# Start-up ordering for the pre-incremented semaphores of the projection-and-gate phase

A Trainium2 kernel in raw Bass, reviewed for correctness before it was run.

## The reference

~~~python
import numpy as np
import jax
import jax.numpy as jnp
def _softmax(x, axis=-1):
    return jax.nn.softmax(x, axis=axis)
def _gelu(x):
    return jax.nn.gelu(x, approximate=True)
def _silu(x):
    return jax.nn.silu(x)
def _sigmoid(x):
    return jax.nn.sigmoid(x)
def _layernorm(x, axis=-1, eps=1e-05):
    m = jnp.mean(x, axis=axis, keepdims=True)
    v = jnp.var(x, axis=axis, keepdims=True)
    return (x - m) / jnp.sqrt(v + eps)
def _scatter_add(tgt, idx, src, axis=0):
    return tgt.at[idx].add(src)
def _segment_sum(src, seg, n):
    return jax.ops.segment_sum(src, seg, n)
kernel_name = 'mk_seq_postln_d1_jaxref_r4_920df3'
def setup_inputs(seed: int=0):
    np.random.seed(seed)
    _w = jnp.asarray
    def _L0_attn_setup():
        import jax, jax.numpy as jnp
        import numpy as np
        B, T, C, H = (2, 512, 256, 16)
        HS = C // H
        def _rope_cos_sin(t, hs):
            pos = jnp.arange(t, dtype=jnp.float32)[:, None]
            i = jnp.arange(1, hs // 2 + 1, dtype=jnp.float32)[None]
            theta = 1.0 / 10000.0 ** (2.0 * (i - 1.0) / hs)
            ang = pos * theta
            return (jnp.cos(ang), jnp.sin(ang))
        def _apply_rope(u, cos, sin):
            u2 = u.reshape(*u.shape[:-1], HS // 2, 2)
            x0, x1 = (u2[..., 0], u2[..., 1])
            c = cos[None, None]
            s = sin[None, None]
            r0 = x0 * c - x1 * s
            r1 = x0 * s + x1 * c
            return jnp.stack([r0, r1], axis=-1).reshape(u.shape)
        key = jax.random.key(seed)
        ks = jax.random.split(key, 5)
        return {'x': jax.random.normal(ks[0], (B, T, C), dtype=jnp.float32), 'W_qkv': jax.random.normal(ks[1], (C, 3 * C), dtype=jnp.float32) * 0.02, 'b_qkv': jax.random.normal(ks[2], (3 * C,), dtype=jnp.float32) * 0.02, 'W_proj': jax.random.normal(ks[3], (C, C), dtype=jnp.float32) * 0.02, 'b_proj': jax.random.normal(ks[4], (C,), dtype=jnp.float32) * 0.02}
    _L0_attn_in = _L0_attn_setup()
    def _L0_ffn_setup():
        import jax, jax.numpy as jnp
        import numpy as np
        B, S, D = (4, 512, 256)
        E = 8
        DFF = 1024
        CAP_FACTOR = 1.25
        key = jax.random.key(seed)
        ks = jax.random.split(key, 4)
        std_gate = float(np.sqrt(0.1 / D))
        inputs = jax.random.normal(ks[0], (B, S, D), dtype=jnp.float32)
        gate_w = jax.random.normal(ks[1], (E, D), dtype=jnp.float32) * std_gate
        w1 = jax.random.normal(ks[2], (E, D, DFF), dtype=jnp.float32) * (1.0 / np.sqrt(D))
        b1 = jnp.zeros((E, DFF), dtype=jnp.float32)
        w2 = jax.random.normal(ks[3], (E, DFF, D), dtype=jnp.float32) * (1.0 / np.sqrt(DFF))
        b2 = jnp.zeros((E, D), dtype=jnp.float32)
        return {'inputs': inputs, 'gate_w': gate_w, 'w1': w1, 'b1': b1, 'w2': w2, 'b2': b2}
    _L0_ffn_in = _L0_ffn_setup()
    _d = {'L0_attn_x': _L0_attn_in['x'], 'L0_attn_W_qkv': _L0_attn_in['W_qkv'], 'L0_attn_b_qkv': _L0_attn_in['b_qkv'], 'L0_attn_W_proj': _L0_attn_in['W_proj'], 'L0_attn_b_proj': _L0_attn_in['b_proj'], 'L0_ffn_gate_w': _L0_ffn_in['gate_w'], 'L0_ffn_w1': _L0_ffn_in['w1'], 'L0_ffn_b1': _L0_ffn_in['b1'], 'L0_ffn_w2': _L0_ffn_in['w2'], 'L0_ffn_b2': _L0_ffn_in['b2']}
    _x0 = _d['L0_attn_x']
    _d['L0_attn_x'] = jax.random.normal(jax.random.fold_in(jax.random.key(seed), 1), (2, 2048, 256), dtype=_x0.dtype)
    del _x0
    return _d
def reference(L0_attn_x, L0_attn_W_qkv, L0_attn_b_qkv, L0_attn_W_proj, L0_attn_b_proj, L0_ffn_gate_w, L0_ffn_w1, L0_ffn_b1, L0_ffn_w2, L0_ffn_b2):
    def _L0_attn_ref(x, W_qkv, b_qkv, W_proj, b_proj):
        import jax, jax.numpy as jnp
        import numpy as np
        B, T, C, H = (2, 512, 256, 16)
        HS = C // H
        def _rope_cos_sin(t, hs):
            pos = jnp.arange(t, dtype=jnp.float32)[:, None]
            i = jnp.arange(1, hs // 2 + 1, dtype=jnp.float32)[None]
            theta = 1.0 / 10000.0 ** (2.0 * (i - 1.0) / hs)
            ang = pos * theta
            return (jnp.cos(ang), jnp.sin(ang))
        def _apply_rope(u, cos, sin):
            u2 = u.reshape(*u.shape[:-1], HS // 2, 2)
            x0, x1 = (u2[..., 0], u2[..., 1])
            c = cos[None, None]
            s = sin[None, None]
            r0 = x0 * c - x1 * s
            r1 = x0 * s + x1 * c
            return jnp.stack([r0, r1], axis=-1).reshape(u.shape)
        b, t, c = x.shape
        qkv = x @ W_qkv + b_qkv
        qkv = qkv.reshape(b, t, H, 3 * HS).transpose(0, 2, 1, 3)
        q, k, v = jnp.split(qkv, 3, axis=-1)
        cos, sin = _rope_cos_sin(t, HS)
        q = _apply_rope(q, cos, sin)
        k = _apply_rope(k, cos, sin)
        att = jnp.einsum('bhqd,bhkd->bhqk', q, k) / jnp.sqrt(jnp.float32(HS))
        causal = jnp.tril(jnp.ones((t, t), dtype=bool))[None, None]
        att = jnp.where(causal, att, jnp.float32(-1000000000.0))
        att = jax.nn.softmax(att, axis=-1)
        y = jnp.einsum('bhqk,bhkd->bhqd', att, v)
        y = y.transpose(0, 2, 1, 3).reshape(b, t, c)
        return y @ W_proj + b_proj
    def _L0_ffn_ref(inputs, gate_w, w1, b1, w2, b2):
        import jax, jax.numpy as jnp
        import numpy as np
        B, S, D = (4, 512, 256)
        E = 8
        DFF = 1024
        CAP_FACTOR = 1.25
        d_model = inputs.shape[-1]
        tokens = inputs.reshape(-1, d_model)
        T = tokens.shape[0]
        num_experts = gate_w.shape[0]
        capacity = int(np.ceil(CAP_FACTOR * T / num_experts))
        logits = jnp.einsum('td,ed->te', tokens.astype(jnp.float32), gate_w)
        probs = jax.nn.softmax(logits, axis=-1)
        expert_idx = jnp.argmax(probs, axis=-1)
        mask = jax.nn.one_hot(expert_idx, num_experts, dtype=jnp.float32)
        ranks = jnp.cumsum(mask, axis=0) - 1.0
        keep = (ranks < capacity) * mask
        pos = ranks.astype(jnp.int32)
        sec_mask = jax.nn.one_hot(pos, capacity, dtype=jnp.float32) * keep[:, :, None]
        combine_weights = probs[:, :, None] * sec_mask
        dispatch = jnp.einsum('tec,td->ecd', sec_mask, tokens)
        h = jax.nn.relu(jnp.einsum('ecd,edh->ech', dispatch, w1) + b1[:, None, :])
        expert_out = jnp.einsum('ech,ehd->ecd', h, w2) + b2[:, None, :]
        ans = jnp.einsum('tec,ecd->td', combine_weights, expert_out)
        return ans.reshape(inputs.shape)
    x = L0_attn_x
    x = _layernorm(x + _L0_attn_ref(x, L0_attn_W_qkv, L0_attn_b_qkv, L0_attn_W_proj, L0_attn_b_proj), axis=-1)
    x = _layernorm(x + _L0_ffn_ref(x, L0_ffn_gate_w, L0_ffn_w1, L0_ffn_b1, L0_ffn_w2, L0_ffn_b2), axis=-1)
    return x
_drawn_inputs = setup_inputs
def setup_inputs(seed=0):
    import zlib
    import numpy as np
    out = dict(_drawn_inputs(seed))
    spreads = {'L0_ffn_b1': (0.0, 0.569), 'L0_ffn_b2': (0.0, 0.406)}
    factors = {'L0_attn_W_qkv': 6.14, 'L0_attn_b_qkv': 4.281, 'L0_attn_W_proj': 3.342}
    for name, (base, spread) in spreads.items():
        noise = np.random.default_rng([zlib.crc32(name.encode()), seed]).standard_normal(out[name].shape)
        drawn = base * np.exp(spread * noise) if base else spread * noise
        out[name] = jnp.asarray(drawn.astype(out[name].dtype))
    for name, factor in factors.items():
        out[name] = (out[name] * factor).astype(out[name].dtype)
    return out
~~~

## The kernel before

This version failed with a semaphore race:

~~~text
SemaphoreRace: DVE (I-14908) increments semaphore 166:y_ready from 2 to 3 and is not ordered after PE (I-14066)'s wait for it >= 2, which can be met by SP (I-13991) (incremented it to 1) and also by this update: on hardware the wait may pass after either.
~~~

Parts that the change does not touch are left out, as marked.

~~~python
import math
from contextlib import ExitStack
import numpy as np
import concourse.bass as bass
from concourse import mybir
F32 = mybir.dt.float32
BF16 = mybir.dt.bfloat16
F32R = mybir.dt.float32r
U32 = mybir.dt.uint32
ALU = mybir.AluOpType
ACT = mybir.ActivationFunctionType
AX = mybir.AxisListType
P = 128
B, T, C, H = 2, 2048, 256, 16
HS = C // H
KT = C // P
E, DFF = 8, 1024
CAP = math.ceil(1.25 * B * T / E)
CHUNK = 512
NCH = T // CHUNK
TPC = CHUNK // P
QKG = 2 * C // P
SCALE = 1.0 / math.sqrt(HS)
EPS = 1e-5
TERMS = [(0, 0), (0, 1), (1, 0), (1, 1), (0, 2), (2, 0)]
NTERM = len(TERMS)
SROWS = NTERM * HS
NPIECE = 3
KROWS = SROWS + NPIECE
HPU = 4
NG = H // HPU
UNITS = B * NG
VW = HS + 1
OW = P // HPU
LOWEST = -3.0e38
def in_register(engine, value):
    return value if isinstance(value, int) else engine.to_reg(value)
ORDER = range(NCH - 1, -1, -1)
STEPS = [(c, kb, max(0, kb * P - c * CHUNK)) for c in ORDER for kb in range(TPC * (c + 1))]
NSTEP = len(STEPS)
LAST = [max(n for n, s in enumerate(STEPS) if s[0] == c) for c in range(NCH)]
DIAG = [n for n, (c, kb, _) in enumerate(STEPS) if kb >= TPC * c]
NQT = T // P
NPROB = 4
LAG = 2
# ... lines 46 to 63 left out
ITEMS, FOLD_AFTER, TURN_AT = max_items()
NRING = len(ITEMS)
NMAXROW = HPU * TPC
assert NRING % 3 == 0
LEAD = TURN_AT[NCH - 1] + 10
# ... lines 69 to 82 left out
PLAN = max_plan()
class GateTensors:
    def __init__(self, nc, kept):
        def sb(name, shape, dt=F32):
            return kept.enter_context(nc.sbuf_tensor(name, shape, dt, side="right"))
# ... lines 88 to 102 left out
def project_and_attend(nc, x, wqk, wv, bqk, rope_cos, rope_sin, ident, store_d, load_d, causal, o_d, no_rows,
                       slots_d, kept, gate_srcs, gate_loaded):
    with ExitStack() as ctx:
        def sb(name, shape, dt=F32, own=ctx):
            return own.enter_context(nc.sbuf_tensor(name, shape, dt))
        def ps(name, shape, dt=F32, own=ctx):
            return own.enter_context(nc.psum_tensor(name, shape, dt))
        def sem(name):
            return ctx.enter_context(nc.semaphore(name))
# ... lines 112 to 167 left out
        CHUNKS = B * NCH
        PIECE_DMAS = 16 * NPIECE * QKG
# ... lines 170 to 185 left out
        N_LOAD = 2 * NTERM
        MAX_DMAS = 16 * NPIECE
        MAX_PRIMED = [1 + MAX_DMAS] + [1] * (NCH - 1)
        N_CUT = NPIECE + 1
        block = ctx.enter_context(nc.Block())
        @block.sync
        def _(sp):
# ... lines 193 to 208 left out
            for semaphore in (o_copied, *o_stored, pair_read):
                sp.sem_inc(semaphore, 1)
            sp.sem_inc(pv_done, NPROB)
            for c in range(NCH):
                sp.sem_inc(max_loaded[c], MAX_PRIMED[c])
            sp.dma_start(id_s[:], ident).then_inc(id_loaded, 16)
            load_x(0)
# ... lines 216 to 641 left out
                                        pattern=[[0, HPU], [1, P]], channel_multiplier=-1).then_inc(masked, 1)
            for m in range(LEAD):
                if isinstance(ITEMS[m], int):
                    cut_maxima(ITEMS[m], 0, m)
            for u in range(0, UNITS):
                for n, (first, stop) in enumerate(PLAN):
                    if n in DIAG:
                        mask(u, n)
                    for m in range(first, stop):
                        v, k = u + m // NRING, m % NRING
                        if isinstance(ITEMS[k], int) and (v < UNITS or k == TURN_AT[0]):
                            cut_maxima(ITEMS[k], v, k if v < UNITS else 0)
        return held
RW = C + 4
PROB, TOKEN = C, C + 1
NOWHERE = 1.0e6
TILES = B * T // P
NBLK = CAP // P
FT = DFF // P
assert CAP == NBLK * P
def project_and_gate(nc, x, o_d, held, gate_loaded, ident, slots_d, out_d, w_whole, w_first):
    with ExitStack() as ctx:
        def sb(name, shape, dt=F32):
            return ctx.enter_context(nc.sbuf_tensor(name, shape, dt))
        def ps(name, shape, dt=F32):
            return ctx.enter_context(nc.psum_tensor(name, shape, dt))
        def sem(name):
            return ctx.enter_context(nc.semaphore(name))
        wproj_s, bproj_s, bv_s, gate_s, id_s = held.wproj_s, held.bproj_s, held.bv_s, held.gate_s, held.id_s
        before_s, ones_s, prefer_s = held.before_s, held.ones_s, held.prefer_s
        slot_base_s, token_s, o_s, x_s = held.slot_base_s, held.token_s, held.o_s, held.x_s
        bias_s = sb("bias_s", [P, C])
        eps_s = sb("eps_s", [P, 1])
        primer = sb("p3_primer", [2, P])
        count_s = sb("count_s", [P, E])
        xb = [sb(f"xb{i}", [P, TPC, C]) for i in range(2)]
        rden = [sb(f"rden{i}", [P, H]) for i in range(2)]
        y_s = [sb(f"y_s{i}", [P, H, HS]) for i in range(2)]
        yT = [sb(f"yT{i}", [P, KT, P]) for i in range(2)]
        res = [sb(f"res{i}", [P, TPC, C]) for i in range(2)]
        stats = [sb(f"stats{i}", [P, 6]) for i in range(2)]
        mv = [sb(f"mv{i}", [P, TPC, 2]) for i in range(2)]
        std = [sb(f"std{i}", [P, TPC]) for i in range(2)]
        rstd = [sb(f"rstd{i}", [P, TPC]) for i in range(2)]
        var1 = [sb(f"var1_{i}", [P, TPC]) for i in range(2)]
        var2 = [sb(f"var2_{i}", [P, TPC]) for i in range(2)]
        std2 = [sb(f"std2_{i}", [P, TPC]) for i in range(2)]
        rstd2 = [sb(f"rstd2_{i}", [P, TPC]) for i in range(2)]
        rows = [sb(f"rows{i}", [P, TPC, RW]) for i in range(2)]
        plain = [sb(f"plain{i}", [P, TPC, C]) for i in range(2)]
        x1T = sb("x1T", [P, KT, CHUNK])
        top = sb("top", [P, TPC])
        shifted = sb("shifted", [P, TPC, E])
        wanted = sb("wanted", [P, TPC, E])
        best = sb("best", [P, TPC])
        onehot = sb("onehot", [P, TPC, E], BF16)
        expd = sb("expd", [P, TPC, E])
        total = sb("total", [P, TPC])
        rank_all = sb("rank_all", [P, TPC, E])
        rank_own = sb("rank_own", [P, TPC, E])
        rank = sb("rank", [P, TPC])
        base_own = sb("base_own", [P, TPC, E])
        slot0 = sb("slot0", [P, TPC])
        dropped = sb("dropped", [P, TPC])
        slot1 = sb("slot1", [P, TPC])
        slot = [sb(f"slot_index{i}", [P, TPC], U32) for i in range(2)]
        psA = [ps(f"psA{i}", [P, CHUNK]) for i in range(2)]
        psB = ps("psB", [P, KT, P])
        psC = [ps(f"psC{i}", [P, CHUNK]) for i in range(2)]
        psD = ps("psD", [P, KT, CHUNK])
        psL = ps("psL", [P, CHUNK])
        logits = psL[:, 0:TPC * E].rearrange("p (t e) -> p t e", e=E)
        ranks = psL[:, 64:64 + TPC * E].rearrange("p (t e) -> p t e", e=E)
        counts = psL[:, 128:128 + E]
        w_loaded, loaded = gate_loaded
        w_first_loaded = sem("w_first_loaded")
        set_up = sem("set_up")
        v_bias_projected = sem("v_bias_projected")
        bias_ready = sem("bias_ready")
        o_turned = sem("o_turned")
        y_ready = sem("y_ready")
        y_turned = sem("y_turned")
        yT_ready = sem("yT_ready")
        projected = sem("projected")
        xb_ready = sem("xb_ready")
        res_ready = sem("res_ready")
        den_ready = sem("den_ready")
        stat_ready = sem("stat_ready")
        mv_ready = sem("mv_ready")
        std_ready = sem("std_ready")
        rstd_ready = sem("rstd_ready")
        var_step = sem("var_step")
        std2_ready = sem("std2_ready")
        rstd2_ready = sem("rstd2_ready")
        rows_ready = sem("rows_ready")
        plain_ready = sem("plain_ready")
        plain_stored = [sem(f"plain_stored{i}") for i in range(2)]
        x1_turned = sem("x1_turned")
        x1T_ready = sem("x1T_ready")
        logits_ready = sem("logits_ready")
        gate_step = sem("gate_step")
        shifted_ready = sem("shifted_ready")
        exp_ready = sem("exp_ready")
        onehot_ready = sem("onehot_ready")
        ranks_ready = sem("ranks_ready")
        slots_ready = sem("slots_ready")
        rows_sent = [sem(f"rows_sent{i}") for i in range(2)]
        NC3 = B * NCH
        n_w = 11
        N_GATE = 15
        primed = (plain_ready, *plain_stored, res_ready, slots_ready, yT_ready, y_ready)
        block = ctx.enter_context(nc.Block())
        @block.sync
        def _(sp):
            for semaphore in primed:
                sp.sem_inc(semaphore, 1)
            def load(n, i):
                sp.dma_start(o_s[i][:], o_d[n]).then_inc(loaded[i], 16)
                sp.dma_start(x_s[i][:], x[n]).then_inc(loaded[i], 16)
            def load_two_ahead(n, i):
                turned, summed = in_register(sp, TPC * (n + 1)), in_register(sp, n + 1)
                sp.wait_ge(w_loaded, 16 * (n_w - 1))
                sp.wait_ge(o_turned, turned)
                sp.wait_ge(xb_ready, summed)
                load(n + 2, i)
            def store(n, i):
                done = in_register(sp, 1 + TPC * (n + 1))
                sp.wait_ge(w_loaded, 16 * (n_w - 1))
                sp.wait_ge(plain_ready, done)
                sp.dma_start(out_d[n], plain[i][:]).then_inc(plain_stored[i], 16)
            load_two_ahead(0, 0)
            for k in range(0, NC3 // 2 - 2):
                for i in (1, 0):
                    n = 2 * k + 2 - i
                    load_two_ahead(n, i)
                    store(n - 1, 1 - i)
            load_two_ahead(NC3 - 3, 1)
            for dst, src in zip(w_whole, w_first):
                sp.dma_start(dst[:], src).then_inc(w_first_loaded, 16)
            for n in range(NC3 - 4, NC3):
                store(n, n % 2)
            for i in range(2):
                sp.wait_ge(plain_stored[i], 1 + 16 * NC3 // 2)
            sp.wait_ge(w_first_loaded, 32)
        @block.tensor
        def _(pe):
            pe.wait_ge(w_loaded, 16 * (n_w - 1))
            for kt in range(KT):
                last = nc.tensor.matmul(psD[:, 0, 0:C], bv_s[:, kt, :], wproj_s[:, kt, :],
                                        start=(kt == 0), stop=(kt == KT - 1))
            last.then_inc(v_bias_projected, 1)
            def turn_o(n, i, h, t):
                if t == 0:
                    pe.wait_ge(loaded[i], 32 * (h + 1))
                if not (isinstance(n, int) and n == 0 and t < 2):
                    pe.wait_ge(y_ready, 1 + TPC * n + t - 1)
                for g in range(NG):
                    last = nc.tensor.transpose(psA[t % 2][:, g * P:(g + 1) * P], o_s[i][:, g, t * P:(t + 1) * P],
                                               id_s[:])
                last.then_inc(o_turned, 1)
            def turn_y(n, t):
                m = TPC * n + t
                pe.wait_ge(y_ready, 1 + m + 1)
                pe.wait_ge(yT_ready, 1 + m)
                for kt in range(KT):
                    last = nc.tensor.transpose(psB[:, kt, :],
                                               y_s[t % 2][:].rearrange("p h d -> p (h d)")[:, kt * P:(kt + 1) * P],
                                               id_s[:])
                last.then_inc(y_turned, 1)
            def project(n, t):
                m = TPC * n + t
                pe.wait_ge(yT_ready, 1 + m + 1)
                pe.wait_ge(res_ready, 1 + m)
                for kt in range(KT):
                    last = nc.tensor.matmul(psC[t % 2][:, 0:C], yT[t % 2][:, kt, :], wproj_s[:, kt, :],
                                            start=(kt == 0), stop=(kt == KT - 1))
                last.then_inc(projected, 1)
            def turn_x1(n, i):
                pe.wait_ge(rows_ready, TPC * (n + 1))
                if n == 0:
                    pe.wait_ge(bias_ready, 1)
                for kt in range(KT):
                    for t in range(TPC):
                        last = nc.tensor.transpose(psD[:, kt, t * P:(t + 1) * P],
                                                   rows[i][:, t, kt * P:(kt + 1) * P], id_s[:])
                last.then_inc(x1_turned, 1)
            def gate_logits(n):
                pe.wait_ge(x1T_ready, KT * (n + 1))
                pe.wait_ge(slots_ready, 1 + n)
                for t in range(TPC):
                    for kt in range(KT):
                        last = nc.tensor.matmul(logits[:, t, :], x1T[:, kt, t * P:(t + 1) * P], gate_s[:, kt, :],
                                                start=(kt == 0), stop=(kt == KT - 1))
                last.then_inc(logits_ready, 1)
            def rank_chunk(n):
                pe.wait_ge(onehot_ready, n + 1)
                nc.tensor.matmul(ranks[:], before_s[:], onehot[:], start=True, stop=False)
                for t in range(TPC - 1):
                    later = TPC - 1 - t
                    nc.tensor.matmul(ranks[:, t + 1:TPC, :], ones_s[:],
                                     onehot[:, t:t + 1, :].to_broadcast([P, later, E]),
                                     start=False, stop=(t == TPC - 2))
                for t in range(TPC):
                    last = nc.tensor.matmul(counts, ones_s[:], onehot[:, t, :], start=(t == 0), stop=(t == TPC - 1))
                last.then_inc(ranks_ready, 1)
            def both(n, i, h, h_next):
                turn_y(n, 0)
                turn_o(n, i, h, 2)
                turn_y(n, 1)
                project(n, 0)
                turn_o(n, i, h, 3)
                turn_y(n, 2)
                project(n, 1)
                turn_x1(n - 1, 1 - i)
                turn_y(n, 3)
                project(n, 2)
                if h_next is not None:
                    turn_o(n + 1, 1 - i, h_next, 0)
                gate_logits(n - 1)
                project(n, 3)
                if h_next is not None:
                    turn_o(n + 1, 1 - i, h_next, 1)
                rank_chunk(n - 1)
            turn_o(0, 0, 0, 0)
            for t in range(TPC):
                if t + 1 < TPC:
                    turn_o(0, 0, 0, t + 1)
                turn_y(0, t)
                if t:
                    project(0, t - 1)
            project(0, TPC - 1)
            turn_o(1, 1, 0, 0)
            turn_o(1, 1, 0, 1)
            for k in range(0, NC3 // 2 - 1):
                both(2 * k + 1, 1, k, k + 1)
                both(2 * k + 2, 0, k + 1, k + 1)
            both(NC3 - 1, 1, NC3 // 2 - 1, None)
            turn_x1(NC3 - 1, 1)
            gate_logits(NC3 - 1)
            rank_chunk(NC3 - 1)
        @block.scalar
        def _(act):
            act.wait_ge(w_loaded, 16 * (n_w - 1))
            act.wait_ge(set_up, 2)
            def copy_yT(n, t):
                act.wait_ge(y_turned, TPC * n + t + 1)
                nc.scalar.activation(yT[t % 2][:], psB[:], ACT.Copy).then_inc(yT_ready, 1)
            def first_root(n, i):
                act.wait_ge(mv_ready, TPC * (n + 1))
                nc.scalar.activation(std[i][:], mv[i][:, :, 1], ACT.Sqrt, bias=eps_s[:]).then_inc(std_ready, 1)
            def second_root(n, i):
                act.wait_ge(var_step, 2 * (n + 1))
                nc.scalar.activation(std2[i][:], var2[i][:], ACT.Sqrt, bias=eps_s[:]).then_inc(std2_ready, 1)
            def copy_x1T(n):
                act.wait_ge(x1_turned, n + 1)
                for kt in range(KT):
                    nc.scalar.activation(x1T[:, kt, :], psD[:, kt, :], ACT.Copy).then_inc(x1T_ready, 1)
            def exponentials(n):
                act.wait_ge(shifted_ready, n + 1)
                nc.scalar.activation(expd[:], shifted[:], ACT.Exp).then_inc(exp_ready, 1)
            def plain_rows(n, i, h, tiles):
                if tiles[0] == 0:
                    act.wait_ge(rstd2_ready, n + 1)
                    act.wait_ge(plain_stored[i], 1 + 16 * h)
                for t in tiles:
                    nc.scalar.activation(plain[i][:, t, :], rows[i][:, t, 0:C], ACT.Copy,
                                         scale=rstd2[i][:, t:t + 1]).then_inc(plain_ready, 1)
            def both(n, i, h_before):
                copy_yT(n, 0)
                second_root(n - 1, 1 - i)
                copy_yT(n, 1)
                plain_rows(n - 1, 1 - i, h_before, (0, 1))
                copy_yT(n, 2)
                plain_rows(n - 1, 1 - i, h_before, (2, 3))
                copy_x1T(n - 1)
                copy_yT(n, 3)
                exponentials(n - 1)
                first_root(n, i)
            for t in range(TPC):
                copy_yT(0, t)
            first_root(0, 0)
            for k in range(0, NC3 // 2 - 1):
                both(2 * k + 1, 1, k)
                both(2 * k + 2, 0, k)
            both(NC3 - 1, 1, NC3 // 2 - 1)
            second_root(NC3 - 1, 1)
            copy_x1T(NC3 - 1)
            plain_rows(NC3 - 1, 1, NC3 // 2 - 1, range(TPC))
            exponentials(NC3 - 1)
        @block.vector
        def _(dve):
            nc.vector.memset(eps_s[:], EPS).then_inc(set_up, 1)
            nc.vector.memset(count_s[:], 0.0).then_inc(set_up, 1)
            for i in range(2):
                nc.vector.memset(rows[i][:, :, C:RW], 0.0).then_inc(set_up, 1)
            dve.wait_ge(set_up, 4)
            dve.wait_ge(w_loaded, 16 * (n_w - 1))
            dve.wait_ge(v_bias_projected, 1)
            nc.vector.tensor_tensor(bias_s[:], psD[:, 0, 0:C], bproj_s[:], ALU.add).then_inc(bias_ready, 1)
            def normalise(n, t):
                m = TPC * n + t
                heads = psA[t % 2][:].rearrange("p (h w) -> p h w", w=OW)
                dve.wait_ge(o_turned, m + 1)
                nc.vector.reciprocal(rden[t % 2][:], heads[:, :, HS]).then_inc(den_ready, 1)
                dve.wait_ge(den_ready, m + 1)
                nc.vector.tensor_tensor(y_s[t % 2][:], heads[:, :, 0:HS],
                                        rden[t % 2][:].unsqueeze(2).to_broadcast([P, H, HS]),
                                        ALU.mult).then_inc(y_ready, 1)
            def residual(n, i, t):
                m = TPC * n + t
                dve.wait_ge(projected, m + 1)
                if t == 0:
                    dve.wait_ge(xb_ready, n + 1)
                nc.vector.tensor_tensor(res[i][:, t, :], psC[t % 2][:, 0:C], xb[i][:, t, :],
                                        ALU.add).then_inc(res_ready, 1)
                dve.wait_ge(res_ready, 1 + m + 1)
                nc.vector.bn_stats(stats[t % 2][:], res[i][:, t, :]).then_inc(stat_ready, 1)
                done = in_register(dve, m + 1)
                dve.wait_ge(set_up, 4)
                dve.wait_ge(stat_ready, done)
                nc.vector.bn_aggr(mv[i][:, t, :], stats[t % 2][:]).then_inc(mv_ready, 1)
            def norm_chunk(n, i, h):
                dve.wait_ge(std_ready, n + 1)
                dve.wait_ge(mv_ready, TPC * (n + 1))
                nc.vector.reciprocal(rstd[i][:], std[i][:]).then_inc(rstd_ready, 1)
                dve.wait_ge(rstd_ready, n + 1)
                nc.vector.tensor_tensor(var1[i][:], mv[i][:, :, 1], rstd[i][:], ALU.mult).then_inc(var_step, 1)
                dve.wait_ge(var_step, 2 * n + 1)
                nc.vector.tensor_tensor(var2[i][:], var1[i][:], rstd[i][:], ALU.mult).then_inc(var_step, 1)
                dve.wait_ge(rows_sent[i], 16 + 16 * TPC * h)
                if not (isinstance(n, int) and n == 0):
                    dve.wait_ge(plain_ready, 1 + TPC * (n - 1))
                for t in range(TPC):
                    nc.vector.tensor_scalar(rows[i][:, t, 0:C], res[i][:, t, :], mv[i][:, t, 0:1],
                                            rstd[i][:, t:t + 1], ALU.subtract, ALU.mult).then_inc(rows_ready, 1)
            def norm_plain(n, i):
                dve.wait_ge(std2_ready, n + 1)
                nc.vector.reciprocal(rstd2[i][:], std2[i][:]).then_inc(rstd2_ready, 1)
            def step(n, k, instruction):
                instruction.then_inc(gate_step, 1)
            def wait_step(n, k):
                dve.wait_ge(gate_step, N_GATE * n + k)
            def per_tile(ap):
                return ap.unsqueeze(2).to_broadcast([P, TPC, E])
            def choose(n):
                dve.wait_ge(logits_ready, n + 1)
                step(n, 1, nc.vector.tensor_reduce(top[:], logits, axis=AX.X, op=ALU.max))
                wait_step(n, 1)
                nc.vector.tensor_tensor(shifted[:], logits, per_tile(top[:]), ALU.subtract).then_inc(shifted_ready, 1)
                dve.wait_ge(shifted_ready, n + 1)
                step(n, 2, nc.vector.scalar_tensor_tensor(wanted[:], shifted[:], 0.0, prefer_s[:],
                                                          ALU.is_equal, ALU.mult))
                wait_step(n, 2)
                step(n, 3, nc.vector.tensor_reduce(best[:], wanted[:], axis=AX.X, op=ALU.max))
                wait_step(n, 3)
                nc.vector.tensor_tensor(onehot[:], wanted[:], per_tile(best[:]), ALU.is_equal).then_inc(onehot_ready, 1)
            def place(n, i):
                dve.wait_ge(onehot_ready, n + 1)
                step(n, 4, nc.vector.tensor_tensor(base_own[:], onehot[:], slot_base_s[:], ALU.mult))
                dve.wait_ge(exp_ready, n + 1)
                step(n, 5, nc.vector.tensor_reduce(total[:], expd[:], axis=AX.X, op=ALU.add))
                wait_step(n, 4)
                step(n, 6, nc.vector.tensor_reduce(slot0[:], base_own[:], axis=AX.X, op=ALU.add))
                wait_step(n, 5)
                step(n, 7, nc.vector.reciprocal(rows[i][:, :, PROB], total[:]))
                dve.wait_ge(ranks_ready, n + 1)
                step(n, 8, nc.vector.tensor_tensor(rank_all[:], ranks, count_s[:].unsqueeze(1).to_broadcast([P, TPC, E]),
                                                   ALU.add))
                step(n, 9, nc.vector.tensor_copy(rows[i][:, :, TOKEN], token_s[:]))
                wait_step(n, 8)
                step(n, 10, nc.vector.tensor_tensor(rank_own[:], rank_all[:], onehot[:], ALU.mult))
                step(n, 11, nc.vector.tensor_tensor(count_s[:], counts, count_s[:], ALU.add))
                wait_step(n, 10)
                step(n, 12, nc.vector.tensor_reduce(rank[:], rank_own[:], axis=AX.X, op=ALU.add))
                wait_step(n, 12)
                step(n, 13, nc.vector.tensor_scalar(dropped[:], rank[:], float(CAP), NOWHERE, ALU.is_ge, ALU.mult))
                step(n, 14, nc.vector.tensor_tensor(slot1[:], slot0[:], rank[:], ALU.add))
                step(n, 15, nc.vector.tensor_scalar(token_s[:], token_s[:], float(CHUNK), None, ALU.add))
                wait_step(n, 15)
                nc.vector.tensor_tensor(slot[i][:], slot1[:], dropped[:], ALU.add).then_inc(slots_ready, 1)
            def both(n, i, h, last=False):
                normalise(n, 2)
                norm_plain(n - 1, 1 - i)
                residual(n, i, 0)
                normalise(n, 3)
                residual(n, i, 1)
                residual(n, i, 2)
                if not last:
                    normalise(n + 1, 0)
                choose(n - 1)
                residual(n, i, 3)
                if not last:
                    normalise(n + 1, 1)
                norm_chunk(n, i, h)
                place(n - 1, 1 - i)
            normalise(0, 0)
            normalise(0, 1)
            for t in range(TPC):
                if t + 2 < TPC:
                    normalise(0, t + 2)
                residual(0, 0, t)
            normalise(1, 0)
            normalise(1, 1)
            norm_chunk(0, 0, 0)
            for k in range(0, NC3 // 2 - 1):
                both(2 * k + 1, 1, k)
                both(2 * k + 2, 0, k + 1)
            both(NC3 - 1, 1, NC3 // 2 - 1, last=True)
            norm_plain(NC3 - 1, 1)
            choose(NC3 - 1)
            place(NC3 - 1, 1)
        @block.gpsimd
        def _(pool):
            for i in range(2):
                nc.gpsimd.dma_start(primer[i:i + 1, :], ident[i:i + 1, :]).then_inc(rows_sent[i], 16)
            pool.wait_ge(w_loaded, 16 * (n_w - 1))
            pool.wait_ge(bias_ready, 1)
            def add_bias(n, i, h):
                pool.wait_ge(loaded[i], 32 * (h + 1))
                if not (isinstance(n, int) and n == 0):
                    pool.wait_ge(res_ready, 1 + TPC * (n - 1))
                nc.gpsimd.tensor_tensor(xb[i][:], x_s[i][:], bias_s[:].unsqueeze(1).to_broadcast([P, TPC, C]),
                                        ALU.add).then_inc(xb_ready, 1)
            def send(n, i):
                done = in_register(pool, 1 + (n + 1))
                pool.wait_ge(w_loaded, 16 * (n_w - 1))
                pool.wait_ge(slots_ready, done)
                for t in range(TPC):
                    nc.gpsimd.indirect_dma_start(
                        slots_d, bass.IndirectOffsetOnAxis(ap=slot[i][:, t:t + 1], axis=0),
                        rows[i][:, t, :], None, bounds_check=E * CAP - 1, oob_is_err=False,
                    ).then_inc(rows_sent[i], 16)
            add_bias(0, 0, 0)
            add_bias(1, 1, 0)
            for k in range(0, NC3 // 2 - 1):
                add_bias(2 * k + 2, 0, k + 1)
                send(2 * k, 0)
                add_bias(2 * k + 3, 1, k + 1)
                send(2 * k + 1, 1)
            for n in (NC3 - 2, NC3 - 1):
                send(n, n % 2)
            for i in range(2):
                pool.wait_ge(rows_sent[i], 16 + 16 * TPC * NC3 // 2)
def experts(nc, slots_d, w_whole, w1, b1, w2, b2, ident, out_d):
    with ExitStack() as ctx:
        def sb(name, shape, dt=F32):
            return ctx.enter_context(nc.sbuf_tensor(name, shape, dt))
        def ps(name, shape, dt=F32):
            return ctx.enter_context(nc.psum_tensor(name, shape, dt))
        def sem(name):
            return ctx.enter_context(nc.semaphore(name))
        id_s = sb("p4_id", [P, P])
        eps_s = sb("p4_eps", [P, 1])
        primer = sb("p4_primer", [2, P])
        w_hi = [[sb(f"w1_hi{i}", [P, KT, DFF], F32R), sb(f"w2_hi{i}", [P, FT, C], F32R)] for i in range(2)]
        w_lo = [[sb(f"w1_lo{i}", [P, KT, DFF], F32R), sb(f"w2_lo{i}", [P, FT, C], F32R)] for i in range(2)]
        b1_s = [sb(f"b1_s{i}", [P, FT]) for i in range(2)]
        b2_s = [sb(f"b2_s{i}", [P, C]) for i in range(2)]
        xe = [sb(f"xe{i}", [P, NBLK, RW]) for i in range(2)]
        token = [sb(f"token{i}", [P, NBLK], U32) for i in range(2)]
        x_hi = [sb(f"x_hi{i}", [P, NBLK * KT, P], F32R) for i in range(2)]
        x_lo = [sb(f"x_lo{i}", [P, NBLK * KT, P], F32R) for i in range(2)]
        h_whole = [sb(f"h_whole{i}", [P, CAP]) for i in range(2)]
        h_hi = sb("h_hi", [P, FT, CAP], F32R)
        h_lo = sb("h_lo", [P, FT, CAP], F32R)
        eo = [sb(f"eo{i}", [P, C]) for i in range(2)]
        z = [sb(f"z{i}", [P, C]) for i in range(2)]
        stats = [sb(f"p4_stats{i}", [P, 6]) for i in range(2)]
        mv = [sb(f"p4_mv{i}", [P, 2]) for i in range(2)]
        std = [sb(f"p4_std{i}", [P, 1]) for i in range(2)]
        rstd = [sb(f"p4_rstd{i}", [P, 1]) for i in range(2)]
        fin = [sb(f"fin{i}", [P, NBLK, C]) for i in range(2)]
        psX = [ps(f"psX{i}", [P, CHUNK]) for i in range(2)]
        psH = [ps(f"psH{i}", [P, CHUNK]) for i in range(4)]
        psY = [ps(f"psY{i}", [P, CHUNK]) for i in range(2)]
        PARTS = [(0, 3), (3, NBLK)]
        PAIRS = [(blk, kt) for blk in range(NBLK) for kt in range(KT)]
        TURNS = [PAIRS[k:k + 4] for k in range(0, len(PAIRS), 4)]
        NT = len(TURNS)
        ALL_TURNS = range(NT)
        TURNS_AT = {2: (0, 1), 3: (2,)}
        TURNS_AFTER = {0: (0, 1), 2: (2,)}
        CUTS = [(0, slice(0, 1)), (0, slice(1, KT)), (1, slice(0, FT // 2)), (1, slice(FT // 2, FT))]
        NCUT = len(CUTS)
        UP_CUTS = {1: 0, 2: 1}
        DOWN_CUTS = {2: 2, 5: 3}
        const_loaded = sem("p4_const")
        eps_set = sem("p4_eps_set")
        w_loaded = sem("p4_w")
        w_hi_ready = sem("w_hi_ready")
        w_lo_ready = sem("w_lo_ready")
        xe_loaded = [sem(f"p4_xe{i}") for i in range(2)]
        turned = sem("turned")
        x_hi_ready = sem("x_hi_ready")
        x_lo_ready = sem("x_lo_ready")
        up_done = sem("up_done")
        relu_done = sem("relu_done")
        h_hi_ready = sem("h_hi_ready")
        h_lo_ready = sem("h_lo_ready")
        y_done = sem("y_done")
        eo_ready = sem("eo_ready")
        z_ready = sem("z_ready")
        stat_ready = sem("p4_stat")
        mv_ready = sem("p4_mvr")
        std_ready = sem("p4_stdr")
        rstd_ready = sem("p4_rstdr")
        fin_ready = sem("fin_ready")
        token_ready = sem("token_ready")
        sent = [sem(f"sent{i}") for i in range(2)]
        block = ctx.enter_context(nc.Block())
        @block.sync
        def _(sp):
            def load_weights(e):
                for dst, src in zip(w_whole, (w1, w2)):
                    sp.dma_start(dst[:], src[e]).then_inc(w_loaded, 16)
            def load_rows(e, i):
                for dst, src in ((xe, slots_d), (b1_s, b1), (b2_s, b2)):
                    sp.dma_start(dst[i][:], src[e]).then_inc(xe_loaded[i], 16)
            sp.dma_start(id_s[:], ident).then_inc(const_loaded, 16)
            load_rows(0, 0)
            load_rows(1, 1)
            sp.wait_ge(w_lo_ready, NCUT)
            load_weights(1)
            for k in range(0, E // 2 - 1):
                for i in range(2):
                    e = 2 * k + i
# ... lines 1168 to 1395 left out
def program(nc, a, out, scratch):
# ... lines 1397 to 1403 left out
    with ExitStack() as kept:
        gate_loaded = (kept.enter_context(nc.semaphore("w3_loaded")),
                       [kept.enter_context(nc.semaphore(f"loaded{i}")) for i in range(2)])
# ... lines 1407 to 1413 left out
        w_whole = (kept.enter_context(nc.sbuf_tensor("w1_whole", [P, KT, DFF], F32)),
                   kept.enter_context(nc.sbuf_tensor("w2_whole", [P, FT, C], F32)))
# ... lines 1416 to 1419 left out
def kernel(L0_attn_x, L0_attn_W_qkv, L0_attn_b_qkv, L0_attn_W_proj, L0_attn_b_proj, L0_ffn_gate_w,
# ... lines 1421 to 1442 left out
    a = {k: nc.dram_tensor(k, v.shape, mybir.dt.from_np(v.dtype), kind="ExternalInput").ap() for k, v in arrays.items()}
    out = nc.dram_tensor("out", [B, T, C], F32, kind="ExternalOutput").ap()
    scratch = [nc.dram_tensor(n, s, dt, kind="Internal").ap() for n, s, dt in (
# ... lines 1446 to 1450 left out
~~~

## The change

The projection-and-gate phase gives several semaphores an initial count of one from the sync engine, so that the first trip of most waits on them needs no special case. The change adds a semaphore `all_primed`, which the sync engine raises after all those initial increments. The tensor, scalar, vector and gpsimd engines wait for it before they touch any of the primed semaphores. Every later increment is then ordered after the initial one, and each wait has one fixed set of increments that can meet it.

~~~diff
--- before.py
+++ after.py
@@ -748,14 +748,16 @@
         rows_sent = [sem(f"rows_sent{i}") for i in range(2)]
         NC3 = B * NCH
         n_w = 11
         N_GATE = 15
+        all_primed = sem("all_primed")
         primed = (plain_ready, *plain_stored, res_ready, slots_ready, yT_ready, y_ready)
         block = ctx.enter_context(nc.Block())
         @block.sync
         def _(sp):
             for semaphore in primed:
                 sp.sem_inc(semaphore, 1)
+            sp.sem_inc(all_primed, 1)
             def load(n, i):
                 sp.dma_start(o_s[i][:], o_d[n]).then_inc(loaded[i], 16)
                 sp.dma_start(x_s[i][:], x[n]).then_inc(loaded[i], 16)
             def load_two_ahead(n, i):
@@ -784,8 +786,9 @@
                 sp.wait_ge(plain_stored[i], 1 + 16 * NC3 // 2)
             sp.wait_ge(w_first_loaded, 32)
         @block.tensor
         def _(pe):
+            pe.wait_ge(all_primed, 1)
             pe.wait_ge(w_loaded, 16 * (n_w - 1))
             for kt in range(KT):
                 last = nc.tensor.matmul(psD[:, 0, 0:C], bv_s[:, kt, :], wproj_s[:, kt, :],
                                         start=(kt == 0), stop=(kt == KT - 1))
@@ -880,8 +883,9 @@
             gate_logits(NC3 - 1)
             rank_chunk(NC3 - 1)
         @block.scalar
         def _(act):
+            act.wait_ge(all_primed, 1)
             act.wait_ge(w_loaded, 16 * (n_w - 1))
             act.wait_ge(set_up, 2)
             def copy_yT(n, t):
                 act.wait_ge(y_turned, TPC * n + t + 1)
@@ -929,8 +933,9 @@
             plain_rows(NC3 - 1, 1, NC3 // 2 - 1, range(TPC))
             exponentials(NC3 - 1)
         @block.vector
         def _(dve):
+            dve.wait_ge(all_primed, 1)
             nc.vector.memset(eps_s[:], EPS).then_inc(set_up, 1)
             nc.vector.memset(count_s[:], 0.0).then_inc(set_up, 1)
             for i in range(2):
                 nc.vector.memset(rows[i][:, :, C:RW], 0.0).then_inc(set_up, 1)
@@ -1053,8 +1058,9 @@
         @block.gpsimd
         def _(pool):
             for i in range(2):
                 nc.gpsimd.dma_start(primer[i:i + 1, :], ident[i:i + 1, :]).then_inc(rows_sent[i], 16)
+            pool.wait_ge(all_primed, 1)
             pool.wait_ge(w_loaded, 16 * (n_w - 1))
             pool.wait_ge(bias_ready, 1)
             def add_bias(n, i, h):
                 pool.wait_ge(loaded[i], 32 * (h + 1))
~~~

## The check

The check is the build for the chip, then a run in the instruction-level simulator with its race detector on. The run must end, and the outputs must be finite and agree with the reference within bounds. The ways it can end:

A. it passes
B. a data race: two accesses to the same memory (SBUF, PSUM or DRAM) that nothing orders, a PSUM bank conflict among them
C. a semaphore race: a wait that different increments can meet, or an increment or clear that is not ordered with a wait and can change what the wait sees
D. deadlock or hang: instructions wait on each other for ever, whether the build finds the cycle, the simulator stops, or the run times out
E. NaN or inf turns up in an output or on the way
F. wrong values: finite, but they differ from the reference by more than the check allows
G. a read of memory that was never written or still holds another tile's data, or an access out of bounds
H. the build refuses the kernel: no space, an operand or instruction that the hardware rules do not allow, or a check of the builder such as low-precision accumulation
I. the chip stops the program with an error

## The review, before the run

**The reported race.** `y_ready` gets +1 from SP and +1 per `normalise` from DVE. PE's `turn_y(0, 0)` waits for 2. Before the change, DVE's first two increments could meet it without SP's. Now SP runs `sp.sem_inc(all_primed, 1)` after the loop over `primed`, and `dve.wait_ge(all_primed, 1)` is DVE's first instruction. The order is SP, DVE 1, DVE 2, so the wait for 2 is met only by SP plus the first `normalise`.

**Other primed semaphores.**
- `res_ready` and `slots_ready` are raised only by DVE, and `yT_ready` and `plain_ready` only by ACT. Both engines now start behind `all_primed`.
- Pool's `add_bias(1)` waits `res_ready >= 1`, which SP has already met.
- `plain_stored[i]` is raised by stores that SP issues after its own prime. ACT waits `1 + 16 * h` before filling `plain[i]`, and the next store needs that fill. The final count is 1 + 4·16 = 65, as waited.
- Pool issues its primer DMAs before the new wait, but they raise only `rows_sent`, which SP does not prime.
- `all_primed` has one increment and four waits for 1, so it cannot be ambiguous or hang. SP waits for nothing before raising it.

**DMA semaphores.**
- `rows_sent[i]` gets 16 from the primer and 64 per send. `norm_chunk(n)` waits 16 + 64·(n//2). The next send into that buffer needs `slots_ready` from `place(n)`, later on DVE. The final wait is 16 + 256 = 272, which is the total.
- `loaded[i]` gets 32 per chunk. A reload waits on both `o_turned` and `xb_ready`, so both readers have passed their wait.

**Buffers reused.**
- `psA`: `turn_o(m)` waits `y_ready >= m`, meaning normalises 0..m-2 are done.
- `y_s`: `turn_o(m)` follows `turn_y(m-2)` on PE, and `normalise(m)` waits for `turn_o(m)`.
- `psB` is guarded by `yT_ready >= 1 + m`, and `psC` by `res_ready >= 1 + m`.
- `yT`: `turn_y(m)` follows `project(m-2)` on PE.
- `psD` and `x1T`: `gate_logits(n-1)` has waited for both copies before `turn_x1(n)`. The bias product in `psD` is protected by `bias_ready`.
- `psL`: logits, ranks and counts share a bank. `gate_logits(n)` waits for `place(n-1)`, and `rank_chunk(n)` waits for `onehot_ready`, after DVE's logits reads. Accumulation groups there run one after another, so no `start` clears an open sum.
- `rows`: `norm_chunk(n)` waits for the send and the plain copy of chunk n-2. The PE transpose is covered through `logits_ready`.
- `rstd2`, `std2`, `var2`, `shifted`, `expd`, `onehot` and `slot` each have a chain through an earlier DVE wait.

**Deadlock.** Prologue and `both(1)` traced with numbers:
- `turn_y(5)` needs yT 6, from ACT's `copy_yT(4)`.
- `project(4)` needs `copy_yT(5)`, behind `second_root(0)`, whose input `norm_chunk(0)` has written.
- `turn_y(7)` needs y 9 from `normalise(7)`, whose `turn_o(7)` precedes it. It also needs `copy_yT(6)`, behind plain rows whose `norm_plain(0)` DVE has passed.
- `gate_logits(0)` needs two x1T copies; `choose(0)` comes before `residual(7)`, whose `project(7)` follows `gate_logits(0)`.
- `rank_chunk(0)` needs `onehot`, already produced.

Later trips repeat this shape. The last trip drops `normalise(n + 1, ...)` and `turn_o(n + 1, ...)` together. `gate_step` counts exactly 15 per chunk.

**Build and values.** One semaphore more fits beside id 166 of the 256 on the core, of which some are reserved. No arithmetic, shape or address changes. The earlier run had already executed the first `turn_o` transposes and `normalise` steps without an uninitialised-read complaint.

**Least trusted.** The previous run stopped near the start of this phase, so that run gives no verdict on the rest of it or on `experts`. Much of `experts` is left out. Its visible start uses no `sem_inc` priming, and its `p4_primer` resembles the `rows_sent` scheme traced above. A second ambiguous wait or a data race there is the main remaining risk; the indirect scatters into `slots_d` come next.

A 77%, B 5%, C 8%, D 3%, E 1%, F 3%, G 1%, H 1%, I 1%

Forecast: A

## The result

The version passed the check.

## Why

**The failing wait.** The earlier run named the pair. PE waits for `y_ready` >= 2, first in `turn_y(0, 0)` through `pe.wait_ge(y_ready, 1 + m + 1)` with m = 0. DVE adds 1 in each `normalise`. The first two, `normalise(0, 0)` and `normalise(0, 1)`, need from other engines, beyond the loaded weights and the bias product that DVE has waited for, only `turn_o(0, 0, 0, 0)` and `turn_o(0, 0, 0, 1)`. PE issues both before that wait, and neither waits on a primed semaphore. So 2 could come from SP plus one DVE increment, or from two DVE increments.

**What orders it now.** SP runs `sp.sem_inc(all_primed, 1)` after the loop over `primed`, and DVE starts with `dve.wait_ge(all_primed, 1)`. SP's increment of `y_ready` is therefore first. DVE's first increment makes 2, and its second cannot be the one that meets the wait. PE's own `pe.wait_ge(all_primed, 1)` gives the same order by a second path, because `normalise` waits `dve.wait_ge(o_turned, m + 1)` and PE raises `o_turned` after its new wait. By reading, either wait alone would order `y_ready`; that is not run.

**Why only `y_ready` was exposed.** By reading, the other primed semaphores already had an order. The first copy that raises `yT_ready` follows `turn_y(0, 0)`, which waits `pe.wait_ge(yT_ready, 1 + m)`, a value only SP can supply. `res_ready` is covered likewise by `project`, and `slots_ready` by `gate_logits`. `plain_ready` and `plain_stored` stand before `yT_ready` in SP's list, so the wait on `yT_ready` covers them. `y_ready` has no such first wait for 1 ahead of DVE's increments. Reordering the list would not have helped, since those two `normalise` steps wait for nothing primed.

**No new hang.** `all_primed` gets one increment and four waits for 1. SP raises it before any wait of its own. Pool's wait stands behind two primer DMAs that raise only `rows_sent`.

**Counts that carry the rest.** From tile 2 on, `turn_o` for tile m waits for `y_ready` >= m: the prime plus m-1 normalises, so tile m-2 has left its `psA` half. Each chunk adds exactly 15 to `gate_step`, matching `N_GATE`. `rows_sent[i]` ends at 16 + 4 · 64 = 272 and `plain_stored[i]` at 1 + 4 · 16 = 65, as waited.

**Shared PSUM bank.** `logits`, `ranks` and `counts` lie in `psL`. Groups there are issued one after another, and the `start=True` of `counts` comes after `ranks` is complete. The Trainium skill's PSUM page says such a start clears bits, not data, so `ranks` stays readable.

**Slips that would have broken it.** Raising `all_primed` before the loop would let engines pass while `y_ready` was still unprimed, and the reported race would return. Putting the wait only on ACT and Pool would leave the same gap, because neither gates the first two `normalise` steps. Neither is run.

**What the runs settle.** The failed run and the passing one differ only in these lines, so the new ordering removed the reported race, and the pass shows nothing later in the program failed the check. They do not show which of the four waits are needed. The lines left out above rest on the pass alone.

## On a chip

A pass leaves open whether the chip's Exp and Sqrt agree as closely: the Trainium skill's page on ScalarE's activation LUTs describes them as table approximations that are not fp32-exact, and nothing shown says whether the simulator uses the same tables. No chip run is shown, so timing and behaviour there are open too.

## The review in hindsight

The forecast was right. The step that decided it is "The order is SP, DVE 1, DVE 2, so the wait for 2 is met only by SP plus the first `normalise`", followed by a check of who raises each other primed semaphore. It also said that the failed run gave no verdict on later code, and kept a second ambiguous wait or a data race in `experts` as its main remaining risk.

One link in the deadlock trace is wrong: "`project(4)` needs `copy_yT(5)`, behind `second_root(0)`". `project` waits `pe.wait_ge(yT_ready, 1 + m + 1)`, which for m = 4 is 6: the prime plus copies 0 to 4. So `project(4)` needs `copy_yT(4)`, which ACT issues before `second_root(0)`; `copy_yT(5)` is what `project(5)` and `turn_y(6)` need. The slip made the chain longer than it is, so the conclusion stood.

It also did not ask why `y_ready` alone was reported. The first waits for 1 on `yT_ready`, `res_ready` and `slots_ready` and the order of the `primed` list answer that for this phase; they say nothing of `experts`, where the review put its remaining risk.

## What to carry to other kernels

When one engine gives a semaphore its starting count and another raises it later, check that the first later increment is ordered after the starting one. A wait above the starting value can otherwise be met by later increments alone. A single flag raised after all the starting counts is one way to get that order; check for each semaphore that its first later increment comes after a wait on the flag, on the engine that raises it or on one whose signal that engine has waited for. Check that the flag is raised last and that its raiser waits for nothing first.
